# A change to a kernel

A Trainium2 kernel in raw Bass. Each change is traced through the code before it is run; then its result is given, and at the end why.

## The inputs

The reference program's inputs, by name, type and shape:

~~~text
x: float32 [64, 32, 512]
itok_B_0_15: int32 [64]
itok_B_6_15: int32 [64]
itok_Bx16_0_63: int32 [64, 16]
itok_B_207_1644: int32 [64]
L0_cond_weights: float32 [16, 32, 32]
L1_cond_base_weight: float32 [512, 512]
L1_cond_base_bias: float32 [512]
L1_cond_lora_A_w: float32 [32, 16, 512]
L1_cond_lora_B_w: float32 [32, 512, 16]
L2_cond_Wq: float32 [4096, 512]
L2_cond_Wk: float32 [1024, 512]
L2_cond_Wv: float32 [1024, 512]
L2_cond_Wo: float32 [512, 4096]
L2_cond_q_norm_w: float32 [128]
L2_cond_k_norm_w: float32 [128]
L2_cond_k_cache: float32 [64, 32, 8, 128]
L2_cond_v_cache: float32 [64, 32, 8, 128]
L3_cond_weights: float32 [16, 32, 32]
~~~

## The kernel

This version passes the check below. Parts that the changes do not touch are left out, as marked.

~~~python
from contextlib import ExitStack
import concourse.bass as bass
import numpy as np
from concourse import mybir
F32 = mybir.dt.float32
F32R = mybir.dt.float32r
I32 = mybir.dt.int32
ALU = mybir.AluOpType
ACT = mybir.ActivationFunctionType
B, C, T = 64, 32, 512
D, HQ, HK = 128, 32, 8
REP = HQ // HK
PAGES, PSIZE, NPP = 64, 32, 16
L = NPP * PSIZE
RANK, LORAS = 16, 32
CONDS = 16
P = 128
BT = P // C
NT = B // BT
HC = T // P
KW = (NPP + 1) * PSIZE
QKB = HQ // 4 + HK // 4
VB = HK // 4
UG = BT * HK
# ... lines 25 to 30 stand in the diff
WO_AT = {UG - 2: 0, UG - 1: 2, 0: 4, 1: 6, 2: 8, 3: 11, 4: 14, 5: H2}
LOW = 11
WO_SPLIT = 8
SCALE = 1.0 / float(np.sqrt(D))
EPS = 1e-6
NEG = -1e30
TWO_PI = 2.0 * np.pi
C1 = 6.28125
C2 = float(np.float32(1.93500518798828125e-3))
C3 = float(np.float32(TWO_PI - 6.28125 - 1.93500518798828125e-3))
ROUND = 1.5 * 2.0 ** 23
PI_IN = float(np.nextafter(np.float32(np.pi), np.float32(0)))
def ge(eng, sem, val):
    if not isinstance(val, int) or val > 0:
        eng.wait_ge(sem, val)
def build(nc, x, cond_row, id_row, bt_row, idx_pages, seq_tok, seq_all, w0, w3, wb, bias,
          lora_a, lora_b, wqk, wv, wo, qn, kn, kT_cache, v_cache, ident_c, iota_c, row_c, invf_c,
          hmask_c, out):
    ctx = ExitStack()
    with ctx:
        def sb(name, shape, dt=F32):
            return ctx.enter_context(nc.sbuf_tensor(name, shape, dt))
        def rounded(name, region_at, offset, n):
            return nc.alloc_sbuf_tensor_at(name, [P, n], F32R, offset=region_at + 4 * offset)
        def sem(name):
            return ctx.enter_context(nc.semaphore(name))
        qkT_d = nc.dram_tensor("qkT_d", (B, D, QKB, P), F32, kind="Internal").ap()
        v_d = nc.dram_tensor("v_d", (REP, NT * P, VB, D), F32, kind="Internal").ap()
        oT_d = nc.dram_tensor("oT_d", (NT, D, BT, T), F32, kind="Internal").ap()
        x2_d = nc.dram_tensor("x2_d", (NT, P, T), F32, kind="Internal").ap()
        atA = -(-nc.sbuf_base // 32) * 32
        regA = sb("regA", [P, HQ * T])
        x2T_hi, x2T_lo = (rounded(f"x2T_{part}", atA, i * HC * NT * P, HC * NT * P)[:, :].rearrange("p (c n) -> p c n", c=HC)
                          for i, part in enumerate(("hi", "lo")))
        WSZ = H2 * T
        wo_hi, wo_lo = (rounded(f"wo_{part}", atA, i * WSZ, WSZ)[:, :] for i, part in enumerate(("hi", "lo")))
        wo_raw = regA[:, WSZ:2 * WSZ]
        KSZ, VSZ, OSZ = (NPP + 1) * HK * PSIZE, 4 * HK * D, VB * D
        KV = KSZ + VSZ + OSZ
        atK = -(-nc.sbuf_base // 32) * 32
        regK = sb("regK", [P, 2 * KV])
# ... lines 72 to 77 stand in the diff
        o3_parts = [rounded(f"o3_{part}", atK, KV + (2 + i) * H2 * P, H2 * P)[:, :] for i, part in enumerate(("hi", "lo"))]
        tabs = regK[:, KV:KV + 4 * NT * D].rearrange("p (k t d) -> p k t d", k=4, t=NT)
        at = [0]
        def inK(n):
            at[0] += n
            assert at[0] <= 2 * KV
            return regK[:, at[0] - n:at[0]]
        x2_sb = [inK(T) for _ in range(4)]
        wb_sb = inK(HC * T).rearrange("p (c n) -> p c n", c=HC)
        x_sb = [inK(T) for _ in range(4)]
        x1_sb = [inK(T) for _ in range(4)]
        x1T_sb = [inK(T) for _ in range(4)]
        bd0 = [inK(P) for _ in range(4)]
        a4 = [inK(BT * HC * RANK).rearrange("p (c n) -> p c n", c=HC) for _ in range(4)]
        b4 = [inK(T) for _ in range(4)]
# ... lines 93 to 99 stand in the diff
        def inC(n):
            at[0] += n
            assert at[0] <= CSZ
            return regC[:, at[0] - n:at[0]]
        def parts(name, n):
            at[0] += n
            assert at[0] <= CSZ
            return rounded(name, atC, at[0] - n, n)[:, :]
        w_hi = [parts(f"w_hi{i}", HC * T) for i in range(2)]
        w_raw = [regC[:, at[0] + i * HC * T:at[0] + (i + 1) * HC * T] for i in range(2)]
        w_lo = [parts(f"w_lo{i}", HC * T) for i in range(2)]
        t12 = [inC(T) for _ in range(4)]
        t1_sb = [t12[i].rearrange("p (h d) -> p h d", h=4) for i in range(2)]
        t2_sb = [t12[2 + i].rearrange("p (h d) -> p h d", h=4) for i in range(2)]
        trig = [regC[:, 4 * HC * T + i * NT * (D // 2):4 * HC * T + (i + 1) * NT * (D // 2)] for i in range(2)]
        qr_sb = [inC(T) for _ in range(4)]
        st_sb = [inC(T) for _ in range(2)]
        sq_sb = inC(T)
        qn_sb = qr_sb[0].rearrange("p (k d) -> p k d", k=4)[:, 0:2, :]
        hmask = qr_sb[0][0:BT * RANK, 2 * P:3 * P]
        invf, seqi = qr_sb[0][:, 3 * P:3 * P + D // 2], qr_sb[0][:, 3 * P + D // 2:4 * P].bitcast(I32)
        idxi = qr_sb[1][:, 0:B * 4].bitcast(I32)
        at[0] = 0
        q_sb = [inC(HK * P) for _ in range(2)]
        oT_hi = parts("oT_hi", H2 * P)
        k_hi, k_lo, q_hi, q_lo = zip(*([parts(f"{name}{i}", n) for name, n in (("k_hi", KW), ("k_lo", KW), ("q_hi", P), ("q_lo", P))]
                                       for i in range(2)))
        o_st = inC(T)
        x2r = inC(T)
# ... lines 129 to 136 stand in the diff
        mask = [sb(f"mask{i}", [P, KW]) for i in range(2)]
        ident = sb("ident", [P, P])
        iota = sb("iota", [P, L])
        rowc = sb("rowc", [P, 1])
        seqt = sb("seqt", [P, NT], I32)
        pos = sb("pos", [P, NT])
        seqf = sb("seqf", [P, B])
        HD = D // 2
        ang, turns, red = (regK[:, KV + (i + 4) * NT * HD:KV + (i + 5) * NT * HD] for i in range(3))
        idx_all = sb("idx_all", [P, (B + 1) * 4], I32)
# ... lines 147 to 150 left out
        w3_sb = sb("w3_sb", [P, CONDS, C])
# ... lines 152 to 160 left out
        S = [ctx.enter_context(nc.psum_tensor(f"S{i}", [P, 1024], F32)) for i in range(2)]
        bank4 = [ctx.enter_context(nc.psum_tensor(f"bank{i}", [P, 512], F32)) for i in range(4, 8)]
        bank = [S[0][:, 0:512], S[0][:, 512:1024], S[1][:, 0:512], S[1][:, 512:1024]] + [b[:, :] for b in bank4]
        pT, oP, yP = bank[4:6], bank[6], bank[7]
        S0 = 512 - 9 * PSIZE
        scores = [S[i][:, S0:S0 + KW] for i in range(2)]
        s_ids, s_const, s_late = sem("s_ids"), sem("s_const"), sem("s_late")
        s_w0, s_la, s_wb, s_bias = sem("s_w0"), sem("s_la"), sem("s_wb"), sem("s_bias")
        s_bin = [sem(f"s_bin{j}") for j in range(4)]
        s_xin = [sem(f"s_xin{j}") for j in range(4)]
        s_ones, s_zero, s_zero3 = sem("s_ones"), sem("s_zero"), sem("s_zero3")
        s_pick = [sem(f"s_pick{j}") for j in range(4)]
        s_pick0 = [sem(f"s_pick0{j}") for j in range(4)]
        s_mm0, s_x1, s_tx1, s_x1T = sem("s_mm0"), sem("s_x1"), sem("s_tx1"), sem("s_x1T")
        s_hmm, s_hT, s_mm1, s_x2 = sem("s_hmm"), sem("s_hT"), sem("s_mm1"), sem("s_x2")
        s_tx2, s_x2T = sem("s_tx2"), sem("s_x2T")
        s_x2st = [sem(f"s_x2st{j}") for j in range(4)]
        s_ang, s_sin, s_tab, s_dve = sem("s_ang"), sem("s_sin"), sem("s_tab"), sem("s_dve")
        s_idx0 = sem("s_idx0")
        s_w, s_whi, s_wlo = sem("s_w"), sem("s_whi"), sem("s_wlo")
        s_x2lo = sem("s_x2lo")
        s_khi, s_klo = sem("s_khi"), sem("s_klo")
        s_vp, s_vc = sem("s_vp"), sem("s_vc")
        s_vst = [sem(f"s_vst{i}") for i in range(2)]
        s_pj, s_ss, s_sd, s_rstd = sem("s_pj"), sem("s_ss"), sem("s_sd"), sem("s_rstd")
        s_rot, s_qr, s_tq, s_qT = sem("s_rot"), sem("s_qr"), sem("s_tq"), sem("s_qT")
        s_qst = [sem(f"s_qst{i}") for i in range(2)]
        s_wo_in, s_wohi, s_wolo = sem("s_wo_in"), sem("s_wohi"), sem("s_wolo")
        s_idx = sem("s_idx")
        s_k = [sem(f"s_k{i}") for i in range(2)]
        s_v = [sem(f"s_v{i}") for i in range(2)]
        s_vs = [sem(f"s_vs{i}") for i in range(2)]
# ... lines 193 to 198 stand in the diff
        s_o3 = [sem(f"s_o3{i}") for i in range(2)]
        s_xy = [sem(f"s_xy{i}") for i in range(2)]
        s_o3hi, s_o3lo, s_wo3, s_x3 = sem("s_o3hi"), sem("s_o3lo"), sem("s_wo3"), sem("s_x3")
        s_bd3 = [sem(f"s_bd3{i}") for i in range(2)]
        s_l3, s_out, s_outst = sem("s_l3"), sem("s_out"), sem("s_outst")
        LATE = 16 * 10
        KLOAD = 16 * (NPP + 2)
        block = ctx.enter_context(nc.Block())
        def tile(i, j):
            return i + j // 4, j % 4, i * 4 + j
        def k_low(engine, b, h, u, slots):
            lo, hi = (k[u % 2].rearrange("p (s t) -> p s t", t=PSIZE)[:, slots, :] for k in (k_lo, k_hi))
            return engine.tensor_tensor(lo, k_sb[b][:, slots, h, :], hi.bitcast(F32), ALU.subtract)
        @block.sync
        def _(sp):
            SP = [mybir.EngineType.SP]
            for dst, src in ((cond[:], cond_row), (ids[:], id_row)):
                sp.dma_start(dst, src).then_inc(s_ids, 16)
            sp.dma_start(w0_sb, w0).then_inc(s_w0, 16)
            def load_x(i, j):
                i, j, t = tile(i, j)
                sp.dma_start(x_sb[j], x[bass.ds(t, 1)].rearrange("a p n -> p (a n)")).then_inc(s_xin[j], 16)
            def load_b(i, j):
                i, j, t = tile(i, j)
                _, rows = nc.values_load_multi_w_load_instructions(
                    ids[0:1, bass.ds(t * BT, BT)], engines=SP, min_val=0, max_val=LORAS - 1)
# ... lines 225 to 235 stand in the diff
                             (btab[:], bt_row), (iota[:], iota_c), (seqi, seq_all), (idxi, idx_pages), (w3_sb[:], w3)):
                sp.dma_start(dst, src).then_inc(s_late, 16)
            sp.wait_ge(s_w, 16)
            sp.dma_start(w_raw[1], wv[1].rearrange("p c n -> p (c n)")).then_inc(s_w, 16)
            with sp.Fori(1, NT // 4) as i:
                for j in range(4):
                    sp.wait_ge(s_x1, i * 4 - 3 + j)
                    load_x(i, j)
                    sp.wait_ge(s_mm1, i * 4 - 3 + j)
                    load_b(i, j)
            sp.wait_ge(s_late, LATE)
            for j in range(VB):
                for t in range(NT):
                    sp.wait_ge(s_vc, j * NT + t + 1)
# ... lines 250 to 254 left out
            def load_pages(b, par):
                _, pages = nc.values_load_multi_w_load_instructions(
# ... lines 257 to 260 left out
            def load_own(b, par):
                sp.dma_start(k_sb[par][:, NPP, :, :].rearrange("p h t -> p (h t)"),
                             qkT_d[bass.ds(b, 1), :, HK:QKB, :].rearrange("a p e n -> p (a e n)")).then_inc(s_k[par], 16)
                sp.dma_start(q_sb[par][:, :],
                             qkT_d[bass.ds(b, 1), :, 0:HK, :].rearrange("a p e n -> p (a e n)")).then_inc(s_k[par], 16)
            def load_own_v(b, par):
                for r in range(REP):
                    sp.dma_start(vo_sb[par][r * C:(r + 1) * C, :],
                                 v_d[r, bass.ds(b * C, C), :, :].rearrange("p j d -> p (j d)")).then_inc(s_vs[par], 16)
# ... lines 270 to 277 left out
            with sp.Fori(0, (QKB - 2) // 2) as ee:
                for k in range(2):
                    e = ee * 2 + k
                    for t in range(NT):
                        store_qk(e, t)
                        if t == NT - LAG:
                            sp.dma_start(w_raw[k],
                                         wqk[bass.ds(e + 2, 1)].rearrange("a p c n -> p (a c n)")).then_inc(s_w, 16)
            for t in range(NT):
                store_qk(QKB - 2, t)
            for t in range(NT):
                store_qk(QKB - 1, t)
                if t == 2:
                    for j in range(2):
                        sp.wait_ge(s_vst[j], 16 * VB * NT // 2)
                    sp.wait_ge(s_qst[0], 16 * ((QKB - 1) * NT // 2 + 1))
# ... lines 294 to 298 left out
            for j in range(2):
                sp.wait_ge(s_qst[j], 16 * QKB * NT // 2)
            sp.dma_start(wo_raw, wo[0]).then_inc(s_wo_in, 16)
            def group(g, first, last):
                for k in range(BT):
                    b = g * BT + (k + 2)
                    if not (last and k >= 2):
# ... lines 306 to 309 left out
                        sp.wait_ge(s_po, g * (2 * BT) + 2 * (k + 1))
# ... lines 311 to 313 left out
                    if last and k == 2:
                        sp.wait_ge(s_klo, NU - HK)
                        sp.wait_ge(s_qp, NU - HK)
                        sp.wait_ge(s_po, NU // 4 - 2)
# ... lines 318 to 325 left out
            with sp.Fori(1, NT - 1) as g:
# ... lines 327 to 330 left out
            sp.wait_ge(s_po, NU // 4)
# ... lines 332 to 356 left out
            with sp.Fori(0, NT // 2 - 2) as gg:
# ... lines 358 to 365 left out
        def _(pool):
            PL = [mybir.EngineType.Pool]
            pool.wait_ge(s_ids, 32)
            pool.wait_ge(s_la, 16)
            def pick(i, j):
                ge(pool, s_hmm, i * 4 - 3 + j)
                _, rows = nc.values_load_multi_w_load_instructions(
                    ids[0:1, bass.ds(i * 16 + 4 * j, BT)], engines=PL, min_val=0, max_val=LORAS - 1)
                for b in range(BT):
                    nc.gpsimd.tensor_copy(a4[j][:, :, b * RANK:(b + 1) * RANK],
                                          la_sb[:, bass.ds(rows[b], 1), :].rearrange("p a (c r) -> p (a c) r", c=HC))\
# ... lines 377 to 379 left out
            with pool.Fori(1, NT // 4) as i:
# ... lines 381 to 391 left out
            nc.gpsimd.memset(ones[:], 1.0).then_inc(s_ones, 1)
            pool.wait_ge(s_ones, 5)
# ... lines 394 to 397 left out
            pool.wait_ge(s_idx, 2)
            for m in range(4):
                gather_v(0, 0, m)
            def add_halves(e, t):
                pool.wait_ge(s_rot, e * NT + t + 1)
                ge(pool, s_tq, e * NT + t - 3)
                qv = qr_sb[t % 4].rearrange("p (h d) -> p h d", h=4)
                for lo, hi in ((0, HD), (HD, 0)):
                    nc.gpsimd.tensor_tensor(qv[:, :, lo:lo + HD], t1_sb[t % 2][:, :, lo:lo + HD],
# ... lines 407 to 413 stand in the diff
                b, h = u // HK % 2, u % HK
                if h == 0:
                    pool.wait_ge(s_k[b], pair * KLOAD + KLOAD)
                ge(pool, s_qk, n - 1)
                q = q_sb[b][:, h * P:(h + 1) * P]
                nc.gpsimd.tensor_tensor(q_hi[u % 2], q, ones[:], ALU.mult).then_inc(s_qhi, 1)
                pool.wait_ge(s_qhi, n + 1)
                nc.gpsimd.tensor_tensor(q_lo[u % 2], q, q_hi[u % 2].bitcast(F32), ALU.subtract)
                pool.wait_ge(s_khi, n + 1)
                k_low(nc.gpsimd, b, h, u, slice(LOW, NPP + 1)).then_inc(s_qp, 1)
            def step(g, u):
                n = g * UG + u
                fixed = isinstance(n, int)
                if not (fixed and n + 4 >= NU):
                    split_q(n + 4, u + 4, g * 2 + (u + 4) // (2 * HK))
                k, m = (u - 10) // HK, (u - 10) % HK
                if m < 4 and not (fixed and not 2 <= g * BT + k + 2 < B):
                    if m == 0:
                        b = g * BT + (k + 2)
                        pool.wait_ge(s_idx, b + 1)
# ... lines 434 to 443 stand in the diff
                gather_v(1, 1, m)
            for u in range(ROT):
                step(0, u)
            with pool.Fori(0, NT - 1) as g:
                for u in range(ROT, UG):
                    step(g, u)
                for u in range(ROT):
                    step(g + 1, u)
            for u in range(ROT, UG):
                step(NT - 1, u)
            pool.wait_ge(s_po, NU // 4)
# ... lines 455 to 457 left out
        def _(act):
            def pick(dst, table, tile, done):
                _, cs = nc.values_load_multi_w_load_instructions(
                    cond[0:1, bass.ds(tile * BT, BT)], engines=[mybir.EngineType.Activation], min_val=0, max_val=CONDS - 1)
                for b in range(BT):
                    at = slice(b * C, (b + 1) * C)
                    nc.scalar.copy(dst[at, at], table[at, bass.ds(cs[b], 1), :].rearrange("p a d -> p (a d)")).then_inc(done, 1)
            def x1_turned(i, j):
                i, j, t = tile(i, j)
                act.wait_ge(s_tx1, t + 1)
                nc.scalar.copy(x1T_sb[j], bank[4]).then_inc(s_x1T, 1)
# ... lines 469 to 471 left out
            def x2_turned(i, j):
                i, j, t = tile(i, j)
                act.wait_ge(s_tx2, t + 1)
                nc.scalar.copy(x2T_hi[:, :, bass.ds(t * P, P)],
                               bank[6 + j % 2].rearrange("p (c n) -> p c n", c=HC)).then_inc(s_x2T, 1)
                act.dma_start(x2_d[bass.ds(t, 1)].rearrange("a p n -> p (a n)"), x2_sb[j]).then_inc(s_x2st[j], 16)
            def split_w(block, k, c):
                if c == 0:
                    act.wait_ge(s_w, 16 * block + 16)
                at = slice(c * T, (c + 1) * T)
                nc.scalar.copy(w_hi[k][:, at], w_raw[k][:, at]).then_inc(s_whi, 1)
            def round1a(i, first, last):
                for j in range(4):
                    if not (last and j == 3):
                        x1_turned(i, j + 1)
                    if not last:
                        pick0(i, j + 4)
                    if not (first and j == 0):
                        x2_turned(i, j - 1)
                    if last:
                        for c in range(2):
# ... lines 493 to 500 stand in the diff
            for j in range(4):
                pick0(0, j)
            x1_turned(0, 0)
            round1a(0, True, False)
            with act.Fori(1, NT // 4 - 1) as i:
                round1a(i, False, False)
            round1a(NT // 4 - 1, False, True)
            x2_turned(NT // 4 - 1, 3)
            for j in range(VB):
                for t in range(NT):
# ... lines 511 to 513 left out
                    nc.scalar.copy(st_sb[t % 2], bank[t % 4]).then_inc(s_vc, 1)
                    if j == 1 and 0 <= t - SPLIT_AT < HC:
                        split_w(VB, 0, t - SPLIT_AT)
# ... lines 517 to 520 left out
            def squares(e, t):
                act.wait_ge(s_pj, e * NT + t + 1)
                for h in range(4):
                    last = nc.scalar.activation(sq_sb[:, h * D:(h + 1) * D], bank[t % 4][:, h * D:(h + 1) * D], ACT.Square,
                                                accum_out=ss[:, t % 4, h:h + 1])
                last.then_inc(s_ss, 1)
                act.wait_ge(s_ss, e * NT + t + 1)
                nc.scalar.activation(sd[:, t % 4, :], ss[:, t % 4, :], ACT.Sqrt, bias=epsc[:], scale=1.0 / D).then_inc(s_sd, 1)
            def evac(e, t):
                act.wait_ge(s_tq, e * NT + t + 1)
                ge(act, s_qst[t % 2], e * 128 + 16 * (t // 2))
                nc.scalar.copy(st_sb[t % 2].rearrange("p (b h s) -> p h b s", b=BT, h=4),
                               bank[4 + t % 2].rearrange("p (h b s) -> p h b s", h=4, b=BT)).then_inc(s_qT, 1)
            def ahead(e, t):
                return (e, t + LAG) if t + LAG < NT else (e + 1, t + LAG - NT)
            for j in range(2):
                act.wait_ge(s_vst[j], 16 * VB * NT // 2)
            act.wait_ge(s_tab, 1)
            for t in range(LAG):
                squares(0, t)
            def block_qk(e, k):
                for t in range(NT):
                    squares(*ahead(e, t))
                    evac(e, t)
                    if 0 <= t - SPLIT_AT < HC:
                        split_w(e + (VB + 1), 1 - k, t - SPLIT_AT)
            block_qk(0, 0)
            with act.Fori(0, QKB // 2 - 1) as ee:
                block_qk(ee * 2 + 1, 1)
                block_qk(ee * 2 + 2, 0)
            def split_k(n, u, pair):
                b, h = u // HK % 2, u % HK
                if h == 0:
                    act.wait_ge(s_k[b], pair * KLOAD + KLOAD)
                ge(act, s_qk, n - 1)
                nc.scalar.copy(k_hi[u % 2].rearrange("p (s t) -> p s t", t=PSIZE), k_sb[b][:, :, h, :]).then_inc(s_khi, 1)
            def exps(n, u):
                act.wait_ge(s_mx, n + 1)
                p = p_sb[u % 4]
                nc.scalar.activation(p, p, ACT.Exp, bias=nmx[:, u % 4:u % 4 + 1],
                                     scale=-1.0, accum_out=rs[:, u % 4:u % 4 + 1]).then_inc(s_exp, 1)
            def out_heads(g, u):
                q = (u - 4) // 4
                act.wait_ge(s_po, g * HK + (q + 1))
                if q % 2 == 0:
# ... lines 566 to 568 left out
                    nc.scalar.copy(oT_hi.rearrange("p (r n) -> p r n", n=P)[:, :, b * C:(b + 1) * C],
                                   oP.rearrange("p (r s) -> p r s", s=C)).then_inc(s_ohi, 1)
                else:
                    ge(act, s_ostst, g * (16 * BT) + 16 * (q // 2))
                    nc.scalar.copy(o_st, oP).then_inc(s_ost, 1)
            def split_wo(half, h, raw):
                if h == 0:
                    act.wait_ge(s_wo_in, 16 * half + 16)
                at = slice(h * T, (h + 1) * T)
                nc.scalar.copy(wo_hi[:, at], raw[:, at]).then_inc(s_wohi, 1)
            def step(g, u):
                n = g * UG + u
                fixed = isinstance(n, int)
                if not (fixed and n + 4 >= NU):
                    split_k(n + 4, u + 4, g * 2 + (u + 4) // (2 * HK))
                if u % 4 == 0:
                    if not (fixed and n + 2 >= NU):
                        exps(n + 2, u + 2)
                    if not (fixed and n == 0):
                        out_heads(g, u)
                act.wait_ge(s_ta, n + 1)
                ge(act, s_pv, n - 1)
                nc.scalar.copy(pT_sb[u % 2], pT[u % 2]).then_inc(s_evA, 1)
                if u % 4 == 3:
                    act.wait_ge(s_tb, g * HK + (u // 4 + 1))
# ... lines 594 to 613 stand in the diff
                    split_wo(0, u - WO_SPLIT, wo_raw)
            with act.Fori(0, NT - 1) as g:
                for u in range(ROT, UG):
                    step(g, u)
                for u in range(ROT):
                    step(g + 1, u)
            for u in range(ROT, UG):
                step(NT - 1, u)
            out_heads(NT - 1, UG)
            def high(g, i):
                act.wait_ge(s_o3[i], (g - i) * 8 + 16)
                ge(act, s_wo3, g - 1)
                nc.scalar.copy(o3_hi[i].rearrange("p (r b s) -> p b r s", b=BT, s=C),
                               o3_raw[i].rearrange("p (b r s) -> p b r s", b=BT, s=C)).then_inc(s_o3hi, 1)
# ... lines 628 to 636 left out
            with act.Fori(1, NT // 2) as gg:
# ... lines 638 to 640 left out
        def _(dve):
# ... lines 642 to 650 left out
            def own_rank(i, j):
                i, j, t = tile(i, j)
                dve.wait_ge(s_hmm, t + 1)
                nc.vector.tensor_tensor(hT[j][0:BT * RANK, :], bank[5][0:BT * RANK, 0:P], hmask, ALU.mult).then_inc(s_hT, 1)
# ... lines 655 to 659 left out
            def x2_low(i, j):
                i, j, t = tile(i, j)
                at = bass.ds(t * P, P)
                dve.wait_ge(s_x2T, t + 1)
                nc.vector.tensor_tensor(x2T_lo[:, :, at], bank[6 + j % 2].rearrange("p (c n) -> p c n", c=HC),
                                        x2T_hi[:, :, at].bitcast(F32), ALU.subtract).then_inc(s_x2lo, 1)
            def split_w(block, k, c):
                dve.wait_ge(s_whi, block * HC + (c + 1))
                at = slice(c * T, (c + 1) * T)
                nc.vector.tensor_tensor(w_lo[k][:, at], w_raw[k][:, at], w_hi[k][:, at].bitcast(F32), ALU.subtract)\
                    .then_inc(s_wlo, 1)
            for j in range(4):
                nc.vector.memset(bd0[j], 0.0).then_inc(s_zero, 1)
                nc.vector.memset(hT[j][BT * RANK:BT * RANK + 1, :], 1.0).then_inc(s_ones, 1)
            def round1a(i, first, last):
                for j in range(4):
                    if not (last and j >= 2):
# ... lines 677 to 680 left out
                    if last:
# ... lines 682 to 688 left out
            with dve.Fori(1, NT // 4 - 1) as i:
# ... lines 690 to 698 left out
            for k, turn in ((0, 0.0), (1, 0.25)):
                link(nc.vector.tensor_scalar(red, ang, 1.0 / TWO_PI, turn, ALU.mult, ALU.add))
                link(nc.vector.tensor_scalar(turns, red, ROUND, None, ALU.add))
                link(nc.vector.tensor_scalar(turns, turns, ROUND, None, ALU.subtract))
# ... lines 703 to 708 left out
            for c in range(HC):
                split_w(VB, 0, c)
            for i in range(2):
                nc.vector.memset(mask[i][:, L:KW], 0.0)
# ... lines 713 to 717 left out
            for k in range(2):
                for half, sign in ((0, 1.0), (HD, -1.0)):
                    w = qn_sb[:, k, half:half + HD].unsqueeze(1).to_broadcast([P, NT, HD])
                    nc.vector.tensor_tensor(tabs[:, 2 * k, :, half:half + HD], cos3, w, ALU.mult)
                    last = nc.vector.scalar_tensor_tensor(out=tabs[:, 2 * k + 1, :, half:half + HD], in0=sin3, scalar=sign,
                                                          in1=w, op0=ALU.mult, op1=ALU.mult)
            link(last)
            nc.vector.memset(epsc[:], EPS).then_inc(s_tab, 1)
            def rotate(e, t, k):
                n = e * NT + t
                dve.wait_ge(s_sd, n + 1)
                nc.vector.reciprocal(rstd[:, t % 4, :], sd[:, t % 4, :]).then_inc(s_rstd, 1)
                ge(dve, s_qr, n * 2 - 2)
                dve.wait_ge(s_rstd, n + 1)
                for m, dst in ((0, t1_sb), (1, t2_sb)):
                    for h in range(4):
                        last = nc.vector.scalar_tensor_tensor(
                            out=dst[t % 2][:, h, :], in0=bank[t % 4][:, h * D:(h + 1) * D], scalar=rstd[:, t % 4, h:h + 1],
                            in1=tabs[:, 2 * k + m, t, :], op0=ALU.mult, op1=ALU.mult)
                last.then_inc(s_rot, 1)
# ... lines 738 to 752 stand in the diff
            def split_k(n, u):
                b, h = u // HK % 2, u % HK
                dve.wait_ge(s_khi, n + 1)
                k_low(nc.vector, b, h, u, slice(0, LOW)).then_inc(s_klo, 1)
            def masked_max(n, u, b):
                if u % HK == 0:
                    dve.wait_ge(s_mask, b + 1)
                dve.wait_ge(s_qk, n + 1)
                nc.vector.memset(hold[:, u % 4:u % 4 + 1], 0.0)
                nc.vector.tensor_tensor_reduce(
                    out=p_sb[u % 4], in0=scores[u % 2], in1=mask[u // HK % 2][:], scale=-SCALE, scalar=3e38,
# ... lines 764 to 767 left out
            def normalise(n, u):
                dve.wait_ge(s_ri, n + 1)
                p, j = p_sb[u % 4], u % 4
                nc.vector.tensor_scalar(po_sb[u // 4 % 2][:, j * C:(j + 1) * C], p[:, L:KW], rinv[:, j:j + 1], None, ALU.mult)
                nc.vector.tensor_scalar(p[:, 0:L], p[:, 0:L], rinv[:, j:j + 1], None, ALU.mult).then_inc(s_p, 1)
            def out_low(g, b):
                dve.wait_ge(s_ohi, g * BT + (b + 1))
                at = slice(b * C, (b + 1) * C)
                nc.vector.tensor_tensor(oT_lo.rearrange("p (r n) -> p r n", n=P)[:, :, at], oP.rearrange("p (r s) -> p r s", s=C),
                                        oT_hi.rearrange("p (r n) -> p r n", n=P)[:, :, at].bitcast(F32), ALU.subtract)\
# ... lines 778 to 782 left out
            def split_wo(half, h, lo, raw):
                dve.wait_ge(s_wohi, half * H2 + h + 1)
                at = slice(h * T, (h + 1) * T)
                nc.vector.tensor_tensor(lo[:, at], raw[:, at], wo_hi[:, at].bitcast(F32), ALU.subtract).then_inc(s_wolo, 1)
            def step(g, u, before):
                n = g * UG + u
                fixed = isinstance(n, int)
                if u % HK == 3 and not (fixed and n + HK >= NU):
                    make_mask(g * BT + (u // HK + 1), (u // HK + 1) % 2)
                if not (fixed and n + 1 >= NU):
                    inverse(n + 1, u + 1)
                if not (fixed and n + 2 >= NU):
                    masked_max(n + 2, u + 2, g * BT + (u + 2) // HK)
                if not (fixed and n + 1 >= NU):
# ... lines 797 to 809 stand in the diff
            inverse(0, 0)
            normalise(0, 0)
            for u in range(ROT):
                if u == 4:
                    for j in range(2):
                        dve.wait_ge(s_qst[j], 16 * QKB * NT // 2)
                step(0, u, None)
                if 0 <= u - WO_SPLIT < H2:
                    split_wo(0, u - WO_SPLIT, wo_lo, wo_raw)
            with dve.Fori(0, NT - 1) as g:
# ... lines 820 to 825 left out
            def low(g, i):
                dve.wait_ge(s_o3hi, g + 1)
                nc.vector.tensor_tensor(o3_lo[i].rearrange("p (r b s) -> p b r s", b=BT, s=C),
                                        o3_raw[i].rearrange("p (b r s) -> p b r s", b=BT, s=C),
                                        o3_hi[i].rearrange("p (r b s) -> p b r s", b=BT, s=C).bitcast(F32), ALU.subtract)\
# ... lines 831 to 844 left out
            with dve.Fori(0, NT // 2 - 1) as gg:
# ... lines 846 to 853 left out
        def _(pe):
            def transposes(dst, src):
                for c in range(4):
                    last = nc.tensor.transpose(dst[:, c * P:(c + 1) * P], src[:, c * P:(c + 1) * P], ident[:])
                return last
# ... lines 859 to 869 left out
            def base(i, j):
# ... lines 871 to 874 left out
                for c in range(HC):
                    last = nc.tensor.matmul(bank[5][0:BT * RANK, 0:P], a4[j][:, c, :],
                                            x1T_sb[j][:, c * P:(c + 1) * P], start=(c == 0), stop=(c == HC - 1))
                last.then_inc(s_hmm, 1)
                for c in range(HC):
                    nc.tensor.matmul(bank[2 + j % 2], x1T_sb[j][:, c * P:(c + 1) * P], wb_sb[:, c, :], start=(c == 0), stop=False)
            def own_adapters(i, j):
# ... lines 882 to 884 left out
                nc.tensor.matmul(bank[2 + j % 2], hT[j][0:BT * RANK + 1, :], b4[j][0:BT * RANK + 1, :], start=False, stop=True)\
# ... lines 886 to 891 left out
            def round1a(i, first, last):
                for j in range(4):
                    if not (last and j >= 2):
                        mix0(i, j + 2)
                    if not (last and j == 3):
# ... lines 897 to 901 left out
            pe.wait_ge(s_ones, 4)
# ... lines 903 to 906 left out
            pe.wait_ge(s_wb, 16)
            pe.wait_ge(s_bias, 64)
            round1a(0, True, False)
            with pe.Fori(1, NT // 4 - 1) as i:
# ... lines 911 to 913 left out
            def project(t, k):
                for c in range(HC):
                    rows, cols = slice(t * P, (t + 1) * P), slice(c * T, (c + 1) * T)
                    for m, (a, w) in enumerate(((x2T_hi, w_hi), (x2T_hi, w_lo), (x2T_lo, w_hi))):
                        last = nc.tensor.matmul(bank[t % 4], a[:, c, rows], w[k][:, cols],
                                                start=(c == 0 and m == 0), stop=(c == HC - 1 and m == 2))
                return last
            for j in range(VB):
                pe.wait_ge(s_wlo, (j + 1) * HC)
                for t in range(NT):
                    if j == 0:
                        pe.wait_ge(s_x2lo, t + 1)
                    ge(pe, s_vc, j * NT + t - 3)
                    project(t, j).then_inc(s_vp, 1)
            def project_qk(e, t, k):
                if t == 0:
                    pe.wait_ge(s_wlo, e * HC + (VB + 1) * HC)
                ge(pe, s_rot, e * NT + t - 3)
                project(t, k).then_inc(s_pj, 1)
            def turn_qk(e, t):
                pe.wait_ge(s_qr, e * (2 * NT) + 2 * t + 2)
                ge(pe, s_qT, e * NT + t - 1)
                transposes(bank[4 + t % 2], qr_sb[t % 4]).then_inc(s_tq, 1)
            def block_qk(e, k, last):
                for t in range(NT):
                    if t + LAG < NT:
                        project_qk(e, t + LAG, k)
# ... lines 941 to 954 stand in the diff
                ge(pe, s_mx, n - 1)
                halves = (slice(0, 9 * PSIZE), slice(9 * PSIZE, KW))
                for m, (q, k) in enumerate(((q_hi, k_hi), (q_hi, k_lo), (q_lo, k_hi))):
                    for at in halves:
                        last = nc.tensor.matmul(scores[u % 2][:, at], q[u % 2], k[u % 2][:, at],
                                                start=(m == 0), stop=(m == 2))
                last.then_inc(s_qk, 1)
            def turn_p(g, u):
                n = g * UG + u
                pe.wait_ge(s_p, n + 1)
                ge(pe, s_evA, n - 1)
                transposes(pT[u % 2], p_sb[u % 4]).then_inc(s_ta, 1)
                if u % 4 == 3:
                    pe.wait_ge(s_evA, n)
                    nc.tensor.transpose(pT[0][:, 0:P], po_sb[u // 4 % 2], ident[:]).then_inc(s_tb, 1)
            def values(g, u):
# ... lines 971 to 974 left out
                    pe.wait_ge(s_v[b], pair * 64 + 64)
                    ge(pe, s_ost, g * BT + u // HK)
                elif j == 0:
                    pe.wait_ge(s_oev, g * BT + (u // HK + 1))
                pe.wait_ge(s_evA, n + 1)
                for m in range(4):
                    last = nc.tensor.matmul(oP[:, j * P:(j + 1) * P], v_sb[b][:, m, u % HK * D:(u % HK + 1) * D],
                                            pT_sb[u % 2][:, m * P:(m + 1) * P],
                                            start=(j == 0 and m == 0), stop=False)
# ... lines 984 to 993 stand in the diff
                    done = nc.tensor.matmul(dst, o[a][:, rows], w[c][:, cols], start=(first and m == 0), stop=(last and m == 2))
                return done
            def out_proj(g, h0, h1):
                if h0 == 0:
                    pe.wait_ge(s_oev, g * BT + BT)
                    pe.wait_ge(s_wolo, H2)
                for h in range(h0, h1):
                    last = split_product(yP, (oT_hi, oT_lo), (wo_hi, wo_lo), h, h == 0, h == H2 - 1)
                if h1 == H2:
                    last.then_inc(s_wo, 1)
            def step(g, u, before):
                n = g * UG + u
                fixed = isinstance(n, int)
                if not (fixed and n + 2 >= NU):
                    score(n + 2, u + 2)
                if u % 4:
                    turn_p(g, u)
                of = g if u >= UG - 2 else before
                if u in WO_AT and WO_AT[u] < H2 and of is not None:
                    out_proj(of, WO_AT[u], WO_AT[(u + 1) % UG])
                if u > 0:
                    values(g, u - 1)
                elif not (fixed and n == 0):
# ... lines 1017 to 1023 stand in the diff
                step(0, u, None)
            with pe.Fori(0, NT - 1) as g:
                for u in range(ROT, UG):
                    step(g, u, None)
                for u in range(ROT):
                    step(g + 1, u, g)
            for u in range(ROT, UG):
                step(NT - 1, u, None)
            values(NT - 1, UG - 1)
            out_proj(NT - 1, WO_AT[0], H2)
            def out_proj3(g, i, first):
                pe.wait_ge(s_o3lo, g + 1)
                ge(pe, s_x3, g - 1)
                for h in range(H2):
                    if first:
                        pe.wait_ge(s_wolo, H2 + h + 1)
                    last = split_product(bank[i], (o3_hi[i], o3_lo[i]), (wo_hi, wo3_lo), h, h == 0, h == H2 - 1)
                last.then_inc(s_wo3, 1)
# ... lines 1042 to 1048 left out
            with pe.Fori(1, NT // 2) as gg:
# ... lines 1050 to 1053 left out
def kernel(x, itok_B_0_15, itok_B_6_15, itok_Bx16_0_63, itok_B_207_1644, L0_cond_weights, L1_cond_base_weight,
# ... lines 1055 to 1058 left out
    def blocks(w, n):
        return np.asarray(w).reshape(n, T, HC, P).transpose(0, 3, 2, 1)
    bt = np.asarray(itok_Bx16_0_63)
    seq = np.asarray(itok_B_207_1644)
    of_row = np.arange(P) // C
    lora_a = np.asarray(L1_cond_lora_A_w).reshape(LORAS, RANK, HC, P).transpose(3, 0, 2, 1).reshape(P, LORAS, HC * RANK)
    arrays = {
        "x": np.asarray(x).reshape(NT, P, T),
# ... lines 1067 to 1070 left out
        "seq_tok": seq.reshape(NT, BT)[:, of_row].T,
# ... lines 1072 to 1074 left out
        "wb": np.asarray(L1_cond_base_weight).reshape(T, HC, P).transpose(2, 1, 0),
        "bias": np.asarray(L1_cond_base_bias).reshape(1, T),
        "lora_a": lora_a,
        "lora_b": np.asarray(L1_cond_lora_B_w).transpose(0, 2, 1),
        "wqk": np.concatenate([blocks(L2_cond_Wq, HK), blocks(L2_cond_Wk, HK // 4)]),
        "wv": blocks(L2_cond_Wv, VB),
        "wo": np.asarray(L2_cond_Wo).reshape(T, 2, H2, D).transpose(1, 3, 2, 0).reshape(2, D, H2 * T),
        "qn": np.repeat(np.asarray(L2_cond_q_norm_w).reshape(1, D), P, axis=0),
        "kn": np.repeat(np.asarray(L2_cond_k_norm_w).reshape(1, D), P, axis=0),
        "kT_cache": np.asarray(L2_cond_k_cache).transpose(0, 3, 2, 1).reshape(PAGES, D, HK * PSIZE),
        "v_cache": np.asarray(L2_cond_v_cache).reshape(PAGES * PSIZE, HK * D),
        "ident_c": np.eye(P, dtype=np.float32),
        "iota_c": np.tile(np.arange(L, dtype=np.float32), (P, 1)),
        "row_c": (np.arange(P) % C).astype(np.float32).reshape(P, 1),
        "invf_c": np.tile((1.0 / 10000.0 ** (np.arange(0, D, 2) / D)).astype(np.float32), (P, 1)),
        "hmask_c": np.repeat(np.repeat(np.eye(BT, dtype=np.float32), RANK, axis=0), C, axis=1),
# ... lines 1091 to 1094 left out
    aps["out"] = nc.dram_tensor("out", (NT, P, T), F32, kind="ExternalOutput").ap()
    build(nc, **aps)
    r = run_bass_kernel_spmd(nc, [arrays], core_ids=[0])
    return np.asarray(r.results[0]["out"]).reshape(B, C, T)
~~~

## The check

Each version is built for the chip and then run in the instruction-level simulator with its race detector on. The run must end, and the outputs must be finite and agree with the reference within bounds. A version can fail by a data race, a semaphore race, a deadlock, NaN or inf, wrong values, a read of memory that it has not written, or a refusal by the build. The simulator fills memory that was never written with NaN and refuses most reads of bytes that still belong to an earlier tile.

## Change 1, to the kernel above

~~~diff
--- before.py
+++ after.py
@@ -25,6 +25,7 @@
 NU = B * HK
 SPLIT_AT = 5
 SPLIT_LAG = 4
+FIRST_AT = {8: 0, 13: 1}
 LAG = 3
 ROT = 24
 H2 = HQ // 2
@@ -72,6 +73,7 @@
         k_sb = [regK[:, i * KV:i * KV + KSZ].rearrange("p (s h t) -> p s h t", s=NPP + 1, h=HK) for i in range(2)]
         v_sb = [regK[:, i * KV + KSZ:i * KV + KSZ + VSZ].rearrange("p (k n) -> p k n", k=4) for i in range(2)]
         vo_sb = [regK[:, i * KV + KSZ + VSZ:(i + 1) * KV] for i in range(2)]
+        vo_lo = [rounded(f"vo_lo{i}", atK, i * KV + KSZ + VSZ, OSZ)[:, :] for i in range(2)]
         wo3_raw = regK[:, 0:WSZ]
         wo3_lo = rounded("wo3_lo", atK, 0, WSZ)[:, :]
         o3_raw = [regK[:, KV + i * H2 * P:KV + (i + 1) * H2 * P] for i in range(2)]
@@ -93,7 +95,7 @@
         hT = [inK(P) for _ in range(4)]
         w0_sb = inK(CONDS * C).rearrange("p (k d) -> p k d", k=CONDS)
         la_sb = inK(LORAS * HC * RANK).rearrange("p (k n) -> p k n", k=LORAS)
-        CSZ = 27 * T
+        CSZ = 29 * T
         atC = -(-nc.sbuf_base // 32) * 32
         regC = sb("regC", [P, CSZ])
         at[0] = 0
@@ -129,8 +131,10 @@
         po_sb = [inC(P) for _ in range(2)]
         p_sb = [inC(KW) for _ in range(4)]
         pT_sb = [inC(L) for _ in range(2)]
-        pTo_sb = inC(4 * P)
+        pTo_hi = parts("pTo_hi", 4 * P)
         oT_lo = parts("oT_lo", H2 * P)
+        pTo_lo = parts("pTo_lo", 4 * P)
+        vo_hi = [parts(f"vo_hi{i}", OSZ) for i in range(2)]
         o3_hi, o3_lo = ((y, x) for x, y in zip((oT_hi, oT_lo), o3_parts))
         xy = [o_st, x2r]
         ones = sb("ones", [P, P])
@@ -193,6 +197,7 @@
         s_qhi, s_qp = sem("s_qhi"), sem("s_qp")
         s_mask, s_qk, s_mx, s_exp, s_ri, s_p = (sem(f"s_{x}") for x in ("mask", "qk", "mx", "exp", "ri", "p"))
         s_ta, s_tb, s_evA, s_evB = sem("s_ta"), sem("s_tb"), sem("s_evA"), sem("s_evB")
+        s_phi, s_vohi, s_volo = sem("s_phi"), sem("s_vohi"), sem("s_volo")
         s_pv, s_po = sem("s_pv"), sem("s_po")
         s_ohi, s_oev, s_ost, s_ostst = sem("s_ohi"), sem("s_oev"), sem("s_ost"), sem("s_ostst")
         s_wo, s_x2r, s_x2y, s_x2yst = sem("s_wo"), sem("s_x2r"), sem("s_x2y"), sem("s_x2yst")
@@ -225,11 +230,16 @@
                 for b in range(BT):
                     sp.dma_start(b4[j][b * RANK:(b + 1) * RANK, :],
                                  lora_b[bass.ds(rows[b], 1)].rearrange("a r n -> r (a n)")).then_inc(s_bin[j], 16)
+            for j in range(2):
+                load_x(0, j)
+            sp.dma_start(la_sb, lora_a).then_inc(s_la, 16)
+            sp.dma_start(wb_sb, wb).then_inc(s_wb, 16)
             for j in range(4):
+                sp.dma_start(b4[j][BT * RANK:BT * RANK + 1, :], bias).then_inc(s_bias, 16)
+            for j in range(2, 4):
                 load_x(0, j)
             sp.wait_ge(s_ids, 32)
             for j in range(4):
-                sp.dma_start(b4[j][BT * RANK:BT * RANK + 1, :], bias).then_inc(s_bias, 16)
                 load_b(0, j)
             sp.dma_start(w_raw[0], wv[0].rearrange("p c n -> p (c n)")).then_inc(s_w, 16)
             for dst, src in ((seqt[:], seq_tok), (invf, invf_c), (rowc[:], row_c), (qn_sb[:, 0, :], qn), (qn_sb[:, 1, :], kn),
@@ -407,7 +417,7 @@
                                             t2_sb[t % 2][:, :, hi:hi + HD], ALU.add).then_inc(s_qr, 1)
             for t in range(NT):
                 add_halves(0, t)
-            with pool.Fori(1, QKB) as e:
+            with pool.Fori(1, QKB - 1) as e:
                 for t in range(NT):
                     add_halves(e, t)
             def split_q(n, u, pair):
@@ -434,10 +444,14 @@
                         pool.wait_ge(s_po, g * (2 * BT) + 2 * (k + 1))
                         next_idx(b + 1, (k + 3) % 4)
                     gather_v((k + 2) % 4, k % 2, m)
-            for u in range(2):
-                split_q(u, u, 0)
+            for t in range(NT):
+                add_halves(QKB - 1, t)
+                if t == NT - 4:
+                    split_q(0, 0, 0)
+            split_q(1, 1, 0)
             pool.wait_ge(s_tq, QKB * NT)
-            nc.gpsimd.memset(pTo_sb, 0.0).then_inc(s_ones, 1)
+            for part in (pTo_hi, pTo_lo):
+                nc.gpsimd.memset(part.bitcast(F32), 0.0).then_inc(s_ones, 1)
             for u in range(2, 4):
                 split_q(u, u, 0)
             for m in range(4):
@@ -493,8 +507,6 @@
                             split_w(j // 2, j // 2, j % 2 * 2 + c)
             for dst, src in ((ident[:], ident_c), (hmask, hmask_c)):
                 act.dma_start(dst, src).then_inc(s_const, 16)
-            act.dma_start(la_sb, lora_a).then_inc(s_la, 16)
-            act.dma_start(wb_sb, wb).then_inc(s_wb, 16)
             act.wait_ge(s_ids, 32)
             act.wait_ge(s_w0, 16)
             act.wait_ge(s_zero, 4)
@@ -594,20 +606,24 @@
                     ge(act, s_po, g * HK + u // 4)
                     for r in range(4):
                         rows = slice(r * C, (r + 1) * C)
-                        last = nc.scalar.copy(pTo_sb[rows, r * P:(r + 1) * P], pT[0][rows, 0:P])
-                    last.then_inc(s_evB, 1)
+                        last = nc.scalar.copy(pTo_hi[rows, r * P:(r + 1) * P], pT[0][rows, 0:P])
+                    last.then_inc(s_phi, 1)
+                if u % HK == 2:
+                    b = u // HK
+                    act.wait_ge(s_vs[b % 2], g * 128 + (b // 2) * 64 + 64)
+                    nc.scalar.copy(vo_hi[b % 2], vo_sb[b % 2]).then_inc(s_vohi, 1)
                 if u % 4 and not (fixed and n + 2 >= NU):
                     exps(n + 2, u + 2)
             for t in range(NT):
                 if t + LAG < NT:
                     squares(QKB - 1, t + LAG)
-                elif t + LAG < NT + 2:
-                    split_k(t + LAG - NT, t + LAG - NT, 0)
+                if t in FIRST_AT:
+                    split_k(FIRST_AT[t], FIRST_AT[t], 0)
                 evac(QKB - 1, t)
             for u in range(2):
                 exps(u, u)
                 split_k(u + 2, u + 2, 0)
-            act.wait_ge(s_ones, 6)
+            act.wait_ge(s_ones, 7)
             for u in range(ROT):
                 step(0, u)
                 if 0 <= u - WO_SPLIT < H2:
@@ -738,15 +754,11 @@
             def block_qk(e, buf, table):
                 for t in range(NT):
                     rotate(e, t, table)
+                    if buf is None and t == NT - 4:
+                        make_mask(0, 0)
+                        split_k(0, 0)
                     if 0 <= t - SPLIT_AT - SPLIT_LAG < HC and buf is not None:
                         split_w(e + (VB + 1), 1 - buf, t - SPLIT_AT - SPLIT_LAG)
-            block_qk(0, 0, 0)
-            with dve.Fori(0, HK // 2 - 1) as ee:
-                block_qk(ee * 2 + 1, 1, 0)
-                block_qk(ee * 2 + 2, 0, 0)
-            block_qk(HK - 1, 1, 0)
-            block_qk(HK, 0, 1)
-            block_qk(HK + 1, None, 1)
             def make_mask(b, par):
                 nc.vector.tensor_scalar(mask[par][:, 0:L], iota[:], seqf[:, bass.ds(b, 1)], NEG, ALU.is_ge, ALU.mult)\
                     .then_inc(s_mask, 1)
@@ -797,13 +809,29 @@
                     normalise(n + 1, u + 1)
                 if not (fixed and n + 4 >= NU):
                     split_k(n + 4, u + 4)
+                if u % 4 == 3:
+                    dve.wait_ge(s_phi, g * HK + (u // 4 + 1))
+                    for r in range(4):
+                        rows, cols = slice(r * C, (r + 1) * C), slice(r * P, (r + 1) * P)
+                        last = nc.vector.tensor_tensor(pTo_lo[rows, cols], pT[0][rows, 0:P], pTo_hi[rows, cols].bitcast(F32),
+                                                       ALU.subtract)
+                    last.then_inc(s_evB, 1)
+                if u % HK == 2:
+                    b = u // HK
+                    dve.wait_ge(s_vohi, g * BT + (b + 1))
+                    nc.vector.tensor_tensor(vo_lo[b % 2], vo_sb[b % 2], vo_hi[b % 2].bitcast(F32), ALU.subtract).then_inc(s_volo, 1)
                 if u % HK == 4:
                     out_low(g, u // HK)
                 if before is not None and u == 6:
                     residual(before)
-            make_mask(0, 0)
-            for u in range(2):
-                split_k(u, u)
+            block_qk(0, 0, 0)
+            with dve.Fori(0, HK // 2 - 1) as ee:
+                block_qk(ee * 2 + 1, 1, 0)
+                block_qk(ee * 2 + 2, 0, 0)
+            block_qk(HK - 1, 1, 0)
+            block_qk(HK, 0, 1)
+            block_qk(HK + 1, None, 1)
+            split_k(1, 1)
             for u in range(2):
                 masked_max(u, u, 0)
                 split_k(u + 2, u + 2)
@@ -941,14 +969,8 @@
                     elif not last:
                         project_qk(e + 1, t + LAG - NT, 1 - k)
                     turn_qk(e, t)
-            pe.wait_ge(s_vc, VB * NT)
-            for t in range(LAG):
-                project_qk(0, t, 0)
-            block_qk(0, 0, False)
-            with pe.Fori(0, QKB // 2 - 1) as ee:
-                block_qk(ee * 2 + 1, 1, False)
-                block_qk(ee * 2 + 2, 0, False)
-            block_qk(QKB - 1, 1, True)
+                    if last and t == NT - LAG:
+                        score(0, 0)
             def score(n, u):
                 pe.wait_ge(s_klo, n + 1)
                 pe.wait_ge(s_qp, n + 1)
@@ -984,10 +1006,12 @@
                 last.then_inc(s_pv, 1)
                 if j == 3:
                     if u % HK == 3:
-                        pe.wait_ge(s_vs[b], (g * 2 + u // (2 * HK)) * 64 + 64)
+                        pe.wait_ge(s_volo, g * BT + (u // HK + 1))
                     pe.wait_ge(s_evB, g * HK + (u // 4 + 1))
                     at = u // 4 % 2 * D
-                    nc.tensor.matmul(oP, vo_sb[b][:, at:at + D], pTo_sb, start=False, stop=True).then_inc(s_po, 1)
+                    for v, p in ((vo_hi, pTo_hi), (vo_hi, pTo_lo), (vo_lo, pTo_hi)):
+                        last = nc.tensor.matmul(oP, v[b][:, at:at + D], p, start=False, stop=(v is vo_lo))
+                    last.then_inc(s_po, 1)
             def split_product(dst, o, w, h, first, last):
                 rows, cols = slice(h * P, (h + 1) * P), slice(h * T, (h + 1) * T)
                 for m, (a, c) in enumerate(((0, 0), (0, 1), (1, 0))):
@@ -1017,7 +1041,14 @@
                     values(g - 1, UG - 1)
                 if u % 4 == 0:
                     turn_p(g, u)
-            score(0, 0)
+            pe.wait_ge(s_vc, VB * NT)
+            for t in range(LAG):
+                project_qk(0, t, 0)
+            block_qk(0, 0, False)
+            with pe.Fori(0, QKB // 2 - 1) as ee:
+                block_qk(ee * 2 + 1, 1, False)
+                block_qk(ee * 2 + 2, 0, False)
+            block_qk(QKB - 1, 1, True)
             score(1, 1)
             pe.wait_ge(s_qT, QKB * NT)
             for u in range(ROT):
~~~

### Trace

1. Hunks in order.
 - Constant `FIRST_AT = {8: 0, 13: 1}`.
 - `vo_lo`, an F32R view on the bytes of `vo_sb` in regK.
 - `CSZ` 27T to 29T.
 - `pTo_sb` becomes `pTo_hi`; `pTo_lo` and `vo_hi` are added in regC.
 - Semaphores `s_phi`, `s_vohi`, `s_volo`.
 - SP: order of the x, la, wb and bias loads; ACT loses la and wb.
 - Pool: last `add_halves` block is unrolled, `split_q(0, 0, 0)` goes after t = 12, two memsets of pTo parts.
 - ACT: pTo copy signals `s_phi`; `vo_hi` copy; `split_k` at t = 8 and 13; `s_ones` 7.
 - DVE: `make_mask(0, 0)` and `split_k(0, 0)` after rotate 12 of the last block; `pTo_lo` and `vo_lo` subtractions; the block calls move below `step`.
 - PE: `score(0, 0)` inside the last block after `turn_qk` 13; three value products.

2. Layout of regC, in fp32 columns. Projection phase: w_hi 0..4096, w_lo[0] (over w_raw[0]) 4096..6144, w_lo[1] 6144..8192, t12 8192..10240 (t1_sb[0] 8192..8704, t1_sb[1] 8704..9216, t2_sb 9216..10240), qr 10240..12288, st to 13312, sq to 13824 = 27T. Attention phase: q_sb 0..2048, oT_hi to 4096, k_hi[0] 4096..4640, k_lo[0] to 5184, q_hi[0] and q_lo[0] to 5440, k_hi[1] 5440..5984, k_lo[1] to 6528, q parts to 6784, o_st to 7296, x2r to 7808, po_sb to 8064, p_sb[0] 8064..8608, p_sb[1] to 9152, p_sb to 10240, pT_sb to 11264, pTo_hi to 11776, oT_lo to 13824, pTo_lo to 14336, vo_hi to 14848 = 29T. The asserts hold exactly. SBUF grows 4096 bytes; the total depends on allocations in left-out lines, so it cannot be formed.

3. Does the SP reordering starve anyone? Pool still waits `s_la` 16, PE `s_wb` 16 and `s_bias` 64, and the same number of increments come. b4's bias row and adapter rows are disjoint. Nothing is held up.

4. Does ACT's `split_k(0, 0, 0)` at t = 8 of e = 9 hit live weights? `squares(9, 11)` just before it waits `s_pj` 156, so block 8 is finished in PE order and w_lo[0] is dead. At t = 13, k_hi[1] ends at 5984, below w_lo[1] at 6144. `s_k[0]` needs 288; SP's load follows `if t == 2` by its printed waits, though lines 294 to 298 are left out. It does not depend on a printed later evac.

5. Do the early steps deadlock? DVE after rotate 12 waits `s_khi` 1, given by ACT at t = 8. Pool after add 12 waits the same. PE after turn 13 waits `s_klo` 1 and `s_qp` 1. ACT evac 14 needs PE past the score, whose feeders need neither evac 14 nor later. The chain is acyclic.

6. Banks of `score(0, 0)`: columns 224..768 of S[0], banks 0 and 1. Their last users are t = 12 and 13. `turn_qk(9, 13)` waits `s_qr` 9*32+28 = 316, so add 13 and therefore rotate 13 are complete, after squares 13. Tokens 14 and 15 sit in banks 2 and 3. No bank conflict.

7. What did the late position of `score(0, 0)` protect besides the banks? DVE, after its last block, runs `split_k(1, 1)` and then `masked_max(0, 0, 0)`, which writes `p_sb[0]`, columns 8064..8608. Those bytes overlap t1_sb[0] at 8192..8608. Token 14 uses t1_sb[14 % 2] = t1_sb[0], and Pool's `add_halves(9, 14)` reads all of it. So that Pool read must finish before the DVE write.

8. Waits on the DVE side, with n = 159 for the last rotate:
 - `ge(dve, s_qr, n * 2 - 2)` waits 316. Two increments per token make that adds through n = 157, token 13. Token 14 would need 318.
 - `s_sd` 160 comes from squares 15, after project 15, which waits `s_rot` 156. No Pool add 14.
 - `split_k(1, 1)` waits `s_khi` 2, from ACT at t = 13, before evac 13.
 - `masked_max(0, 0, 0)` waits `s_mask` 1 and `s_qk` 1. `s_qk` 1 now comes after `turn_qk(9, 13)` (316 again), `s_klo` 1 and `s_qp` 1; `s_qp` 1 is signalled by Pool after add 12.
 None of them covers `add_halves(9, 14)`. The `tensor_tensor_reduce` into `p_sb[0]` is therefore unordered with that read.

9. Was this ordered earlier? The old `score(0, 0)` followed turn 15 (`s_qr` 320), and `split_q(0, ...)` followed all adds. That is the edge the move takes away. The rest of p_sb: `masked_max(1, 1, 0)` waits `s_qk` 2, and `score(1, 1)` is after turn 15, so p_sb[1] over t1_sb[0] and t1_sb[1] is covered. The only exposed one is p_sb[0]. VectorE and GpSimd are independent processors in the Trainium skill's overview, ordered only by semaphores, so the program text gives no order here.

10. k_lo[1] by DVE (5984..6336) overlaps w_lo[1] from 6144; it runs after rotate 15, thus after project 15 is complete. Pool's `split_q(1, 1, 0)` follows add 15, which waits `s_rot` 160. Both close.

11. pTo parts: the memsets follow `s_tq` 160, so qr[2] under pTo_hi is read out. `s_ones` totals 4 + 1 + 2 = 7, matching `act.wait_ge(s_ones, 7)`. DVE reads pT[0] after `s_phi`, and `values` waits `s_evB` before the next `turn_p` into pT[0]. The rewrite of pTo_hi waits `s_po`, and pTo_lo follows through `s_phi`. Each DVE subtraction has one PSUM input and F32R outputs in SBUF.

12. vo parts: ACT waits `s_vs` g*128 + (b//2)*64 + 64, two batches per parity per g, 64 each. vo_hi[b % 2] was last read for b-2, whose `s_po` ACT already waited on in `out_heads`. DVE waits `s_vohi`, PE waits `s_volo` g*4 + b + 1. In step u = 3 DVE waits for ACT, which waits `s_tb`, which needs `s_p` already given in step 2. No cycle.

13. Weighing: buffers, counts and the three-product form hold. The missing edge in step 8 is in straight-line code on every schedule, between Pool's read of t1_sb[0] for token 14 and DVE's write of p_sb[0]. Timing may let Pool finish first and leave the values right, but a race detector should report it. The forecast is a data race; the remaining doubt is whether the detector sees it and what left-out lines hold.

Verdict before the run: it fails with a data race (chance of passing: 12 in 100).

### Result

The version failed with a data race.

~~~text
RaceCondition: Single-core race (core 0)
WRITE(regC) without proper synchronization with prior op READ(regC) which is Pool instruction #397, but this WRITE is only synchronized with Pool instructions through #396.
Prior Instruction I-5080 :  PL TensorTensor wait:S[s_tq]>=155 out=[dt.float32@regC_set+11264:[[14848, 128], [128, 4], [1, 64]]] in=[dt.float32@regC_set+8192:[[14848, 128], [128, 4], [1, 64]], dt.float32@regC_set+9280:[[14848, 128], [128, 4], [1, 64]]] op=AluOpType.add  update:S[s_qr]++1
Current Instruction I-10466 : DVE TENSOR_TENSOR_REDUCE_ADD_MIN out=[dt.float32@regC_set+8064:[[14848, 128], [1, 544]], dt.float32@nmx_set:[[4, 128], [1, 1]]] in=[dt.float32@S0_set+224:[[1024, 128], [1, 544]], dt.float32@mask0_set:[[544, 128], [1, 544]], 300000000000000000000000000000000000000, -0.08838834764831843] isa_opcode=174 verify=True op_name=TENSOR_TENSOR_REDUCE_ADD_MIN rd1_en=True subdim=0 shape=CustomDveShape.TTSS imm2=0.0 row=1 perf_max=0 stateful=False 
~~~

## Trying a fix

Steps 7 to 9 found this fault. Pool #397, waiting `s_tq` 155, is token 14's first add, reading t1_sb[0] at 8192; DVE I-10466 writes p_sb[0] from 8064. Coverage through #396 is `s_qr` 316. DVE must wait for the remaining adds before `masked_max(0, 0, 0)`, keeping the early score.

~~~diff
--- before.py
+++ after.py
@@ -833,4 +833,5 @@
             block_qk(HK + 1, None, 1)
             split_k(1, 1)
+            dve.wait_ge(s_qr, 2 * QKB * NT)
             for u in range(2):
                 masked_max(u, u, 0)
~~~

The count 2 * 10 * 16 = 320 is the total of `s_qr`, so every Pool read of t1_sb and t2_sb precedes the first write into p_sb. Adds 14 and 15 need only `s_rot` 159 and 160, already issued by DVE, and `s_tq` 155 and 156 from turns before `score(0, 0)`, so no cycle appears. No space is added. The doubt is a second fault in the three-product part, which had not yet run. Chance of passing: 85 in 100.

The patched version passed the check.

The run confirms that the DVE wait closes the race and deadlocks nothing; the patched version was not run on a chip. The early `score(0, 0)` stays. The wait orders more than needed: 318 covers token 14, while 320 also holds `masked_max(0, 0, 0)` behind token 15, whose adds read `t1_sb[1]` from 8704, past the end of `p_sb[0]` at 8608.

## Why change 1 failed

The rule comes from the Trainium skill's overview: engines are independent and only semaphores order them. Before the change, `score(0, 0)` followed turn 15, which waits `s_qr` 320, so `s_qk` 1 carried every add to DVE.

A chip is exposed too. If Pool lags, the add takes scores in place of the key products that `rotate` left in `t1_sb[0]`. Whether it lags in practice was not tried on a chip.

The trace in hindsight. Steps 7 and 8 decided it, and they hold.

Recounted without a difference: the layout up to 14848, banks 0 and 1 for columns 224..768, `s_pj` 156, `s_k[0]` 288, `s_ones` 7 and the `s_vs` terms.

Step 4 leans on left-out SP lines for the first key load, and step 2 leaves the SBUF total open. The build produced a program, which settles the space doubt. The race in step 8 was certain from the code; step 13's doubt about the detector is settled. No second fault was named, and the patched version passed with the three-product part in place.

To carry over. When a first score or similar step is moved ahead of the last items of the previous phase, recount which item each remaining wait proves, and compare every buffer written after it with the earlier phase's buffers laid over the same bytes.
